# A change to a kernel

A Trainium2 kernel in raw Bass. Each change is traced through the code before it is run; then its result is given, and at the end why.

## The inputs

The reference program's inputs, by name, type and shape:

~~~text
x: float32 [16, 256, 512]
ctx_1024: float32 [16, 256, 512]
g_xattn: float32 [1]
g_ffn: float32 [1]
L0_xattn_igate_w: float32 [8, 1536]
L0_xattn_igate_b: float32 [8]
L0_xattn_fgate_w: float32 [8, 1536]
L0_xattn_fgate_b: float32 [8]
L0_xattn_ln_scale: float32 [512]
L0_ffn_router_w: float32 [16, 512]
L0_ffn_expert_gate: float32 [16, 512, 256]
L0_ffn_expert_up: float32 [16, 512, 256]
L0_ffn_expert_down: float32 [16, 256, 512]
L0_ffn_shared_gate: float32 [512, 512]
L0_ffn_shared_up: float32 [512, 512]
L0_ffn_shared_down: float32 [512, 512]
~~~

## The kernel

This version passes the check below. Parts that the changes do not touch are left out, as marked.

~~~python
from contextlib import ExitStack
import concourse.bass as bass
from concourse import mybir
F32 = mybir.dt.float32
F32R = mybir.dt.float32r
BF16 = mybir.dt.bfloat16
I32 = mybir.dt.int32
U32 = mybir.dt.uint32
ALU = mybir.AluOpType
ACT = mybir.ActivationFunctionType
AX_X = mybir.AxisListType.X
P = 128
B, S, D = 16, 256, 512
NH, DH = 8, 64
E, I = 16, 256
IS = 512
PARTS = ((0, 0), (0, 1), (1, 0))
FG = 32
TOPK = 2
T = B * S
ST = S // P
NT = T // P
DC = D // P
# ... lines 24 to 27 left out
QK_SCALE = DH ** -0.5
# ... lines 29 to 39 left out
PIECE = 512
RAW = 3
TRI = S + P
VW = DH + 1
# ... lines 44 to 47 left out
    def __init__(self, sem, per=1, start=0):
        self.sem, self.per, self.start = sem, per, start
    def upto(self, n, k=None):
        value = n * self.per + (self.per if k is None else k)
        if isinstance(value, int) and value <= 0:
            return 0
        return value + self.start
class Item:
    def __init__(self, i, offset):
        self.i, self.offset = i, offset
        self.n = i * 2 + offset
        self.half = i + offset // 2
        self.par = offset % 2
    def __add__(self, k):
        return Item(self.i, self.offset + k)
class Tile:
    def __init__(self, i, offset):
        self.i, self.offset = i, offset
        self.n = i * 8 + offset
        self.half = i * 4 + offset // 2
        self.lap4 = i * 2 + offset // 4
        self.lap8 = i + offset // 8
        self.par, self.four, self.eight = offset % 2, offset % 4, offset % 8
    def __add__(self, k):
        return Tile(self.i, self.offset + k)
def flamingo_kernel(nc, x, ctx_in, g_xattn, g_ffn, igate_w, igate_b, fgate_w, fgate_b, ln_scale,
# ... lines 74 to 84 left out
    with ExitStack() as stack:
# ... lines 86 to 89 left out
        bank = [stack.enter_context(nc.psum_tensor(f"bank{n}", [P, 512], F32)) for n in range(8)]
        TP, SM, MB, QK, HO, FF = bank[0], bank[1], bank[2:4], bank[4:6], bank[6], bank[7]
        GU = [FF, TP, FF, FF]
        row_columns = SM[:, 0:ST * (FG + NH)].rearrange("p (j n) -> p j n", j=ST)
        ident = sb("ident", [P, P])
        identb = sb("identb", [P, P], BF16)
# ... lines 96 to 98 left out
        mask_b = sb("mask_b", [P, P], BF16)
        head_sel = sb("head_sel", [P, NH, P], BF16)
# ... lines 101 to 117 left out
        area = [sb("area0", [P, EW]), sb("area1", [P, 2 * ST * NH * VW + 4 * TRI])]
        assert 2 * DC * S + ST * D == EW
# ... lines 120 to 123 left out
        xnT = area[0][:, 0:2 * DC * S].rearrange("p (a c s) -> p a c s", a=2, c=DC)
        ctxT = sb("ctxT", [P, 2, DC, S])
# ... lines 126 to 129 left out
        gates = sb("gates", [FG + NH, S])
        f_row = sb("f_row", [FG + NH, S])
        cum_row = f_row[0:NH, :]
        key_max_rest = sb("key_max_rest", [2 * FG + NH, S])
        key_max = key_max_rest[0:FG + NH, :]
        max_rest = key_max_rest[2 * FG:2 * FG + NH, :]
        logit_row = sb("logit_row", [E, S])
        key_log = sb("key_log", [P, 2, ST, NH])
        max_row = sb("max_row", [NH, S])
        max_mid = sb("max_mid", [2 * FG + NH, S], BF16)[2 * FG:2 * FG + NH, :]
        max_parts = sb("max_parts", [P, 2, S], BF16)
# ... lines 141 to 148 left out
        heads = area[0][:, 2 * DC * S:EW].rearrange("p (j d) -> p j d", j=ST)
# ... lines 150 to 158 left out
        rows = x2n[0:E].rearrange("p a j d -> p (a j) d")
        gate_rows, router_rows = rows[:, 0:3, :].rearrange("p a d -> p (a d)"), rows[:, 3, :]
        x2nT = sb("x2nT", [P, 2, DC, S], F32R)
# ... lines 162 to 177 left out
        silu_t = sb("silu_t", [P, S])
        sh_act = sb("sh_act", [P, 2, S])
        sh_actT = sb("sh_actT", [P, 2, SC, S], F32R)
# ... lines 181 to 203 left out
        act_t, act_g, act_a = (ctxT[:, :, k, :] for k in range(3))
# ... lines 205 to 222 left out
        h_rstd_made = event("h_rstd_made")
# ... lines 224 to 239 left out
        qk_made = event("qk_made", NH)
        max_spread = event("max_spread", NH)
        decay_made = event("decay_made", NH)
        c_made = event("c_made", NH)
        pv_made = event("pv_made", NH)
        norm_step = event("norm_step", 4 * NH // 2)
        heads_made = event("heads_made", NH // 2)
        post_step = event("post_step", 5 * ST)
        x2_made = event("x2_made", ST)
# ... lines 249 to 317 left out
        def _(sp):
# ... lines 319 to 324 left out
            def load_piece(e, k):
                to = raw[:, k % RAW, :]
                if k < DC:
                    for at, of in ((0, expert_gate), (I, expert_up)):
                        src = of[bass.ds(e, 1), k * P:(k + 1) * P, :].rearrange("a p i -> (a p) i")
                        sp.dma_start(to[:, at:at + I], src).then_inc(raw_in[k % RAW].sem, 16)
                else:
                    src = expert_down[bass.ds(e, 1), (k - DC) * P:(k - DC + 1) * P, :].rearrange("a p i -> (a p) i")
                    for at in (0, I):
                        sp.dma_start(to[:, at:at + I], src[:, at:at + I]).then_inc(raw_in[k % RAW].sem, 16)
# ... lines 335 to 346 left out
            def store_normed(b):
                sp.wait_ge(x2n_made.sem, x2n_made.upto(b.n))
                apart(sp)
                sp.wait_ge(normed_out[b.par].sem, normed_out[b.par].upto(b.half - 1))
# ... lines 351 to 353 left out
            def store_base(b):
                sp.wait_ge(base_made.sem, base_made.upto(b.n))
                apart(sp)
                sp.wait_ge(base_stored[b.par].sem, base_stored[b.par].upto(b.half - 1))
# ... lines 358 to 360 left out
            def step(t, more=True, x_more=True, pieces=True, first=False, last=False, route=True, rest=True):
                C, G, H = t + 3, t + -1, t + -2
                e = None if last else t.n + 1
                e_next = None if last else (0 if first == "end" else t.n + 2)
                if pieces:
                    for k in range(3):
                        next_piece(t, k, e, 0 if last else e_next)
# ... lines 368 to 373 left out
                if x_more:
                    sp.wait_ge(x_in[C.par].sem, x_in[C.par].upto(C.half - 1))
                    apart(sp)
                    if not isinstance(C.n, int) or C.n >= BASE:
                        sp.wait_ge(base_stored[C.par].sem, base_stored[C.par].upto(C.half - BASE // 2))
# ... lines 379 to 409 left out
            step(Item(0, B - 1), more=False, x_more=False, last=True)
# ... lines 411 to 454 left out
        def _(pool):
# ... lines 456 to 473 left out
            def other_constants():
                const(g.memset(identb[:], 0.0))
# ... lines 476 to 478 left out
                const(g.memset(mask_b[:], 0.0))
                const(g.memset(head_sel[:], 0.0))
                const(g.memset(v_aug[:], 1.0))
                const(g.memset(taken[:], 0.0))
                const(g.memset(max_parts[:], 0.0))
# ... lines 484 to 488 left out
                select(identb[:], 1.0, ALU.not_equal, 0, 1, [[-1, P]])
                select(before_b[:], 0.0, ALU.is_gt, 0, -1, [[1, P]])
                select(mask_b[:], MASK, ALU.is_ge, 0, -1, [[1, P]])
                for part in range(3):
                    select(head_sel[:], 1.0, ALU.not_equal, -32 * part, 1, [[-1, NH], [0, P]])
# ... lines 494 to 501 left out
            def values(b):
                pool.wait_ge(c_in[b.par].sem, c_in[b.par].upto(b.half))
                pool.wait_ge(pv_made.sem, pv_made.upto(b.n - 2))
                apart(pool)
                g.tensor_copy(v_aug[:, b.par, :, :, 0:DH],
# ... lines 507 to 527 left out
            def x2_stats(b):
                rstd(b, x2_var_made, x2_var, x2_rstd, x2_rstd_made)
# ... lines 530 to 534 left out
            def split_shared():
                for k in range(3):
# ... lines 537 to 540 left out
                    whole = slice(k * DC * D, (k + 1) * DC * D)
# ... lines 542 to 550 left out
            def piece(t, k):
                pool.wait_ge(piece_hi.sem, piece_hi.upto(t.n, k + 1))
                apart(pool)
                at = slice(k * PIECE, (k + 1) * PIECE)
                g.tensor_tensor(split[:, 1, at], raw[:, k % RAW, :], split[:, 0, at], ALU.subtract
                                ).then_inc(piece_lo.sem, 1)
# ... lines 557 to 561 left out
            def step(t, ahead=True, front=True, attend=True, route=True, rest=True):
                N, F, A, G, H = t + 2, t + 1, t, t + -1, t + -2
                if rest:
                    keep(H, 1)
                if attend:
                    piece(A, 0)
                if route:
                    h_stats(G)
                if attend:
                    piece(A, 1)
# ... lines 572 to 577 left out
                if attend:
                    piece(A, 2)
                if route:
                    x2_stats(G)
                if front:
                    values(F)
                if attend:
                    piece(A, 3)
                if rest and route:
                    scatter(H)
                if attend:
                    piece(A, 4)
                if route:
                    keep(G, 0)
                if attend:
                    piece(A, 5)
            def drain(G, H):
                keep(H, 1)
                h_stats(G)
                x2_stats(G)
# ... lines 598 to 614 left out
            step(Item(0, B - 1), ahead=False, front=False)
            drain(Item(0, B - 1), Item(0, B - 2))
            pad_rows()
            step(Item(0, B + 1), ahead=False, front=False, attend=False, route=False)
# ... lines 619 to 658 left out
        def _(act):
# ... lines 660 to 679 left out
            def turn_ctx(b, j):
                act.wait_ge(ctx_turned.sem, ctx_turned.upto(b.n, j + 1))
                act.wait_ge(qk_made.sem, qk_made.upto(b.n - 2))
                turn_out(j, ctxT[:, b.par]).then_inc(ctxT_made.sem, 1)
            def turn_x(b, j):
                act.wait_ge(xn_turned.sem, xn_turned.upto(b.n, j + 1))
                turn_out(j, xnT[:, b.par]).then_inc(xnT_made.sem, 1)
            def turn(b, j):
                act.wait_ge(x2_turned.sem, x2_turned.upto(b.n, j + 1))
                act.wait_ge(sh_made.sem, sh_made.upto(b.n - 1))
                turn_out(j, x2nT[:, 0]).then_inc(x2nT_made.sem, 1)
            def log_gates(b):
                act.wait_ge(f_abs_made.sem, f_abs_made.upto(b.n))
                s.activation(f_row[FG:, :], f_row[FG:, :], ACT.Exp, scale=-1.0).then_inc(f_exp_made.sem, 1)
                act.wait_ge(f_exp_made.sem, f_exp_made.upto(b.n))
                s.activation(f_row[FG:, :], f_row[FG:, :], ACT.Ln, bias=1.0).then_inc(f_ln_made.sem, 1)
# ... lines 696 to 699 left out
                             ).then_inc(floor_made.sem, 1)
            def head(b, h):
                act.wait_ge(key_made.sem, key_made.upto(b.n))
                act.wait_ge(max_spread.sem, max_spread.upto(b.n, h + 1))
                act.wait_ge(c_made.sem, c_made.upto(b.n, h - 1))
                k = h % 2
                s.activation(decay[:, k, 0:S], MB[k][:, 0:S], ACT.Exp,
                             bias=key_log[:, b.par, 0, h:h + 1], scale=-1.0)
                s.activation(decay[:, k, S:TRI], MB[k][:, S:TRI], ACT.Exp,
                             bias=key_log[:, b.par, 1, h:h + 1], scale=-1.0).then_inc(decay_made.sem, 1)
            def top(b):
                act.wait_ge(gap_made.sem, gap_made.upto(b.n))
                s.activation(gap_exp[:, :], gap[:, :], ACT.Exp).then_inc(gap_exp_made.sem, 1)
            def shared(b, m):
                act.wait_ge(sh_made.sem, sh_made.upto(b.n, m + 1))
                act.wait_ge(sh_silu_made.sem, sh_silu_made.upto(b.n, m))
                s.activation(silu_t[:, :], GU[m][:, 0:S], ACT.Tanh, scale=0.5).then_inc(sh_tanh_made.sem, 1)
            def keep(b, m):
                act.wait_ge(sh_act_made.sem, sh_act_made.upto(b.n, m + 1))
                act.wait_ge(sh_down_made.sem, sh_down_made.upto(b.n - 1))
                s.copy(sh_actT[:, 0, m, :], sh_act[:, m % 2, :]).then_inc(sh_hi_made.sem, 1)
            def piece(t, k):
                act.wait_ge(raw_in[k % RAW].sem, raw_in[k % RAW].upto(t.n * 2 + k // RAW))
                apart(act)
                if isinstance(t.n, int) and t.n == 0:
                    act.wait_ge(shared_in.sem, shared_in.upto(2))
                else:
                    act.wait_ge(piece_out[k].sem, piece_out[k].upto(t.n - 1))
                    apart(act)
                s.copy(split[:, 0, k * PIECE:(k + 1) * PIECE], raw[:, k % RAW, :]).then_inc(piece_hi.sem, 1)
            def pad_rows():
                act.wait_ge(pads_made.sem, pads_made.upto(0))
                for e in range(E // 2, 3 * E // 4):
                    row = act.value_load(pad_tab[0:1, e:e + 1], min_val=0, max_val=DUMP - P)
                    act.dma_start(routed[bass.ds(row, P), :], pad_meta[:, :]).then_inc(padded.sem, 16)
            def step(t, front=True, attend=True, route=True, rest=True):
# ... lines 736 to 785 stand in the diff
                    shared(G, 1)
                if front:
                    columns(F)
            def drain(G, H):
                keep(H, 1)
                shared(H, 2)
                keep(H, 2)
                top(H)
                shared(H, 3)
                keep(H, 3)
                turn(G, 0)
                turn(G, 1)
                top(G)
                shared(G, 0)
                keep(G, 0)
                shared(G, 1)
            step(Item(0, -1), attend=False, route=False, rest=False)
            step(Item(0, 0), route=False, rest=False)
            step(Item(0, 1), rest=False)
            step(Item(0, 2))
            with act.Fori(0, (B - 6) // 2) as i:
                step(Item(i, 3))
                step(Item(i, 4))
            step(Item(0, B - 3))
            step(Item(0, B - 2))
            step(Item(0, B - 1), front=False)
            drain(Item(0, B - 1), Item(0, B - 2))
            pad_rows()
            step(Item(0, B + 1), front=False, attend=False, route=False)
            def copy_x(t):
                act.wait_ge(xt_turned.sem, xt_turned.upto(t.n))
                s.copy(xtT[:, 0, t.par, :], bank[t.par][:, :]).then_inc(xtT_made.sem, 1)
            def tanh_gate(t):
                act.wait_ge(gu_made.sem, gu_made.upto(t.n))
                s.activation(act_t[:, t.par, :], bank[2 + t.par][:, 0:I], ACT.Tanh, scale=0.5
# ... lines 821 to 853 left out
        def _(pe):
            mm, tr = nc.tensor.matmul, nc.tensor.transpose
# ... lines 856 to 859 left out
            for c in range(DC):
                last = tr(SM[:, (3 * DC + c) * 16:(3 * DC + c + 1) * 16],
                          router_rows[:, c * P:(c + 1) * P], ident[0:E, 0:E])
            last.then_inc(wT_made.sem, 1)
            pe.wait_ge(wT_copied.sem, 7)
            def turn_tile(src):
                for c in range(DC):
                    last = tr(TP[:, c * P:(c + 1) * P], src[:, c * P:(c + 1) * P], ident[:, :])
                return last
            def turn(b, j, front):
                pe.wait_ge(x2n_made.sem, x2n_made.upto(b.n, j + 1))
                pe.wait_ge(x2lo_made.sem, x2lo_made.upto(b.n, j))
                if front:
                    pe.wait_ge(xnT_made.sem, xnT_made.upto(b.n + 2))
                else:
                    pe.wait_ge(xnT_made.sem, xnT_made.upto(B - 1))
                turn_tile(x2n[:, b.par, j, :]).then_inc(x2_turned.sem, 1)
            def turn_ctx(b, j):
                pe.wait_ge(c_in[b.par].sem, c_in[b.par].upto(b.half))
                pe.wait_ge(ctxT_made.sem, ctxT_made.upto(b.n, j))
                pe.wait_ge(xnT_made.sem, xnT_made.upto(b.n - 1))
                pe.wait_ge(x2lo_made.sem, x2lo_made.upto(b.n - 3))
                pe.wait_ge(sh_act_made.sem, sh_act_made.upto(b.n - 3, 2))
                turn_tile(cs_in[:, b.par, j, :]).then_inc(ctx_turned.sem, 1)
            def turn_x(b, j):
                pe.wait_ge(xn_made.sem, xn_made.upto(b.n, j + 1))
                pe.wait_ge(ctxT_made.sem, ctxT_made.upto(b.n))
                pe.wait_ge(xnT_made.sem, xnT_made.upto(b.n, j))
                turn_tile(xn[:, :]).then_inc(xn_turned.sem, 1)
            def gates_pe(b):
                pe.wait_ge(xnT_made.sem, xnT_made.upto(b.n))
                pe.wait_ge(ctxT_made.sem, ctxT_made.upto(b.n))
                pe.wait_ge(key_made.sem, key_made.upto(b.n - 1))
                for c in range(2 * DC):
                    src = (xnT if c < DC else ctxT)[:, b.par, c % DC, :]
                    last = mm(SM[0:FG + NH, 0:S], gate_wT[:, c, :], src, start=(c == 0), stop=(c == 2 * DC - 1))
                last.then_inc(gates_made.sem, 1)
            def columns(b, route):
                pe.wait_ge(pool_const.sem, POOL_CONSTS)
                pe.wait_ge(row_step.sem, row_step.upto(b.n, 5))
                if route:
                    pe.wait_ge(logits_made.sem, logits_made.upto(b.n - 2))
                else:
                    pe.wait_ge(gates_read.sem, gates_read.upto(b.n))
                apart(pe)
# ... lines 905 to 928 stand in the diff
                pe.wait_ge(v_made.sem, v_made.upto(b.n))
                if h % 2 == 0:
                    pe.wait_ge(heads_made.sem, heads_made.upto(b.n, h // 2))
                r = 2 * k * VW
                mm(HO[:, r:r + VW], cmat[:, k, 0:P], v_aug[:, b.par, 0, h, :], start=True, stop=True)
                mm(HO[:, r + VW:r + 2 * VW], cmat[:, k, P:S], v_aug[:, b.par, 0, h, :],
                   start=True, stop=False)
                mm(HO[:, r + VW:r + 2 * VW], cmat[:, k, S:TRI], v_aug[:, b.par, 1, h, :],
                   start=False, stop=True).then_inc(pv_made.sem, 1)
            def rank(b, front, attend):
                pe.wait_ge(chosen_made.sem, chosen_made.upto(b.n, 2))
                if front:
                    pe.wait_ge(gates_read.sem, gates_read.upto(b.n + 3))
                elif attend:
                    pe.wait_ge(key_made.sem, key_made.upto(b.n + 2))
                mm(SM[:, 0:E], before_b[:, :], chosen[:, 0, :], start=True, stop=False)
                mm(SM[:, 0:E], ones_b[:, :], taken[:, b.par, :], start=False, stop=True)
                mm(SM[:, E:2 * E], before_b[:, :], chosen[:, 1, :], start=True, stop=False)
                mm(SM[:, E:2 * E], ones_b[:, :], taken_mid[:, :], start=False, stop=True
                   ).then_inc(ranks_made.sem, 1)
            def router(b, front):
                pe.wait_ge(x2lo_made.sem, x2lo_made.upto(b.n))
                pe.wait_ge(place_step.sem, place_step.upto(b.n - 1, 1))
                if front:
                    pe.wait_ge(gates_read.sem, gates_read.upto(b.n + 2))
                for c in range(DC):
                    for p, (w_part, x_part) in enumerate(PARTS):
                        last = mm(SM[:, 0:S], router_wT[:, w_part, c, :], x2nT[:, x_part, c, :],
                                  start=(c + p == 0), stop=(c == DC - 1 and p == 2))
                last.then_inc(router_made.sem, 1)
            def logits_pe(b):
                pe.wait_ge(logit_row_made.sem, logit_row_made.upto(b.n))
                apart(pe)
                for j in range(ST):
                    last = tr(SM[:, j * E:(j + 1) * E], logit_row[:, j * P:(j + 1) * P], ident[0:E, 0:E])
                last.then_inc(logits_turned.sem, 1)
            def shared(b, m):
                pe.wait_ge(shared_in.sem, shared_in.upto(0))
                pe.wait_ge(x2lo_made.sem, x2lo_made.upto(b.n))
                if m == 0:
                    pe.wait_ge(base_made.sem, base_made.upto(b.n - 1))
                elif m > 1:
                    pe.wait_ge(sh_act_made.sem, sh_act_made.upto(b.n, 1 if m == 2 else 3))
                for at, w in ((0, sh_gate), (S, sh_up)):
                    for c in range(DC):
                        for p, (w_part, x_part) in enumerate(PARTS):
                            last = mm(GU[m][:, at:at + S], w[:, w_part, c, m * P:(m + 1) * P], x2nT[:, x_part, c, :],
                                      start=(c + p == 0), stop=(c == DC - 1 and p == 2))
                last.then_inc(sh_made.sem, 1)
            def shared_down(b, j):
                pe.wait_ge(sh_act_made.sem, sh_act_made.upto(b.n))
                if j:
                    pe.wait_ge(base_made.sem, base_made.upto(b.n, j))
                for m in range(SC):
                    pe.wait_ge(sh_lo_made.sem, sh_lo_made.upto(b.n, m + 1))
                    for p, (w_part, x_part) in enumerate(PARTS):
                        last = mm(FF[:, :], sh_actT[:, x_part, m, j * P:(j + 1) * P], sh_down[:, w_part, m, :],
                                  start=(m + p == 0), stop=(m == SC - 1 and p == 2))
                last.then_inc(sh_down_made.sem, 1)
            def count_rows(b):
                pe.wait_ge(chosen_made.sem, chosen_made.upto(B - 1))
                pe.wait_ge(place_step.sem, place_step.upto(B - 1, 1))
                mm(SM[:, 0:E], ones_b[:, :], taken[:, B % 2, :], start=True, stop=True).then_inc(counts_made.sem, 1)
# ... lines 992 to 1055 stand in the diff
                turn(G, 0, False)
                shared_down(H, 0)
                turn(G, 1, False)
                rank(H, False, False)
                router(G, False)
                shared_down(H, 1)
                logits_pe(G)
                rank(G, False, False)
                count_rows(G)
                shared(G, 0)
                shared(G, 1)
            step(Item(0, -1), attend=False, route=False, rest=False)
            step(Item(0, 0), route=False, rest=False)
            step(Item(0, 1), rest=False)
            step(Item(0, 2))
            with pe.Fori(0, (B - 6) // 2) as i:
                step(Item(i, 3))
                step(Item(i, 4))
            step(Item(0, B - 3))
            step(Item(0, B - 2))
            step(Item(0, B - 1), front=False)
            drain(Item(0, B - 1), Item(0, B - 2))
            pe.wait_ge(table_step.sem, TABLE_STEPS)
            tr(SM[0:1, 0:P], tile_info[:, 2:3], ident[:, :])
            tr(SM[0:1, P:2 * P], tile_info[:, 3:4], ident[:, :]).then_inc(tables_turned.sem, 1)
            step(Item(0, B + 1), front=False, attend=False, route=False)
            def turn_rows(n, t, k):
                pe.wait_ge(xt_in[k].sem, n)
                pe.wait_ge(xt_lo_made.sem, xt_lo_made.upto(t.n - 2))
                for c in range(DC):
                    last = tr(bank[t.par][:, c * P:(c + 1) * P], xt[:, k, c * P:(c + 1) * P], ident[:, :])
                last.then_inc(xt_turned.sem, 1)
            def expert_of(t):
                return pe.value_load(expert_tab[0:1, bass.ds(t.n, 1)], min_val=0, max_val=E - 1)
            def gate_up(t, e, slot):
                pe.wait_ge(expert_in.sem, e + 1)
                pe.wait_ge(xt_lo_made.sem, xt_lo_made.upto(t.n))
                pe.wait_ge(act_made.sem, act_made.upto(t.n - 2))
                for c in range(DC):
                    for p, (w_part, x_part) in enumerate(PARTS):
                        last = mm(bank[2 + t.par][:, :], xtT[:, x_part, t.par, c * P:(c + 1) * P],
                                  w_gu[:, bass.ds(slot, 1), w_part, c, :].rearrange("p a i -> p (a i)"),
                                  start=(c + p == 0), stop=(c == DC - 1 and p == 2))
                last.then_inc(gu_made.sem, 1)
            def turn_act(t):
                pe.wait_ge(act_made.sem, act_made.upto(t.n))
                pe.wait_ge(actT_made.sem, actT_made.upto(t.n - 1))
                for c in range(IC):
                    last = tr(bank[4][:, c * P:(c + 1) * P], act_a[:, t.par, c * P:(c + 1) * P], ident[:, :])
                last.then_inc(act_turned.sem, 1)
            def down(t):
# ... lines 1107 to 1109 left out
                for c in range(IC):
                    for p, (w_part, x_part) in enumerate(PARTS):
                        last = mm(bank[5 + t.par][:, :], act_aT[:, x_part, t.par, c * P:(c + 1) * P],
                                  w_dn[:, bass.ds(slot, 1), w_part, c, :].rearrange("p a i -> p (a i)"),
                                  start=(c + p == 0), stop=(c == IC - 1 and p == 2))
                last.then_inc(y_made.sem, 1)
# ... lines 1116 to 1139 left out
        def _(dve):
# ... lines 1141 to 1163 left out
            def stats(b):
                dve.wait_ge(x_in[b.par].sem, x_in[b.par].upto(b.half))
# ... lines 1166 to 1180 left out
            def read_gates(b):
                dve.wait_ge(gates_made.sem, gates_made.upto(b.n))
                for k in range(2):
                    rows = slice(k * FG, k * FG + NH)
                    v.tensor_scalar(gates[rows, :], SM[rows, 0:S], gate_bias[rows, :], None, ALU.add
                                    ).then_inc(gates_read.sem, 1)
                dve.wait_ge(gates_read.sem, gates_read.upto(b.n))
                v.scalar_tensor_tensor(f_row[FG:, :], gates[FG:, :], -1.0, gates[FG:, :], ALU.mult, ALU.max
                                       ).then_inc(f_abs_made.sem, 1)
            def rows(b):
# ... lines 1191 to 1195 left out
                v.tensor_tensor_scan(cum_row[:, :], one[FG:FG + NH, :].to_broadcast([NH, S]), f_row[FG:, :],
# ... lines 1197 to 1206 left out
                dve.wait_ge(max_spread.sem, max_spread.upto(b.n - 2))
                v.tensor_copy(max_parts[0:NH, b.par, :], max_row[:, :]).then_inc(row_step.sem, 1)
                dve.wait_ge(row_step.sem, row_step.upto(b.n, 6))
                v.tensor_tensor(max_rest[:, :], max_row[:, :], max_parts[0:NH, b.par, :], ALU.subtract
# ... lines 1211 to 1214 left out
                v.tensor_copy(max_parts[32:32 + NH, b.par, :], max_mid[:, :]).then_inc(row_step.sem, 1)
                v.tensor_tensor(max_parts[64:64 + NH, b.par, :], max_rest[:, :], max_mid[:, :],
                                ALU.subtract).then_inc(row_step.sem, 1)
            def columns(b):
                dve.wait_ge(columns_turned.sem, columns_turned.upto(b.n))
                dve.wait_ge(decay_made.sem, decay_made.upto(b.n - 2))
                v.tensor_copy(key_log[:, b.par], row_columns[:, :, 0:NH]).then_inc(key_made.sem, 1)
                v.tensor_copy(max_log[:, :, :], row_columns[:, :, FG:]).then_inc(key_made.sem, 1)
            def head(b, h):
                k = h % 2
                dve.wait_ge(qk_made.sem, qk_made.upto(b.n, h + 1))
                dve.wait_ge(decay_made.sem, decay_made.upto(b.n, h + 1))
                dve.wait_ge(pv_made.sem, pv_made.upto(b.n, h - 1))
                v.scalar_tensor_tensor(cmat[:, k, :], QK[k][:, 0:TRI], QK_SCALE, decay[:, k, :],
                                       ALU.mult, ALU.mult).then_inc(c_made.sem, 1)
            def out_pair(b, q):
                dve.wait_ge(pv_made.sem, pv_made.upto(b.n, 2 * q + 2))
                dve.wait_ge(floor_made.sem, floor_made.upto(b.n))
                pair = HO[:, 0:2 * ST * VW].rearrange("p (h j w) -> p h j w", h=2, w=VW)
                v.scalar_tensor_tensor(norm[:, :, :], pair[:, :, :, DH], -1.0,
                                       norm_floor[:, b.par, :, 2 * q:2 * q + 2].rearrange("p j h -> p h j"),
                                       ALU.mult, ALU.max).then_inc(norm_step.sem, 1)
                dve.wait_ge(norm_step.sem, norm_step.upto(b.n, 4 * q + 1))
                v.tensor_tensor(norm_abs[:, :, :], pair[:, :, :, DH], norm[:, :, :], ALU.max
                                ).then_inc(norm_step.sem, 1)
                dve.wait_ge(norm_step.sem, norm_step.upto(b.n, 4 * q + 2))
                v.tensor_scalar(norm_e[:, :, :], norm_abs[:, :, :], NORM_EPS, None, ALU.add
                                ).then_inc(norm_step.sem, 1)
                dve.wait_ge(norm_step.sem, norm_step.upto(b.n, 4 * q + 3))
                v.reciprocal(norm_inv[:, :, :], norm_e[:, :, :]).then_inc(norm_step.sem, 1)
                dve.wait_ge(norm_step.sem, norm_step.upto(b.n, 4 * q + 4))
                v.tensor_tensor(
                    heads[:, :, 2 * q * DH:(2 * q + 2) * DH].rearrange("p j (h d) -> p h j d", h=2),
                    pair[:, :, :, 0:DH], norm_inv[:, :, :].unsqueeze(3).to_broadcast([P, 2, ST, DH]),
                    ALU.mult).then_inc(heads_made.sem, 1)
# ... lines 1250 to 1264 left out
            def x2_add(b):
                dve.wait_ge(post_step.sem, post_step.upto(b.n, 3 * ST))
                dve.wait_ge(h_rstd_made.sem, h_rstd_made.upto(b.n))
                for j in range(ST):
                    v.scalar_tensor_tensor(base_tile(b, j), heads[:, j, :], h_rstd[:, j:j + 1],
                                           base_tile(b, j), ALU.mult, ALU.add
                                           ).then_inc(x2_made.sem, 1)
            def x2_stats(b):
                for j in range(ST):
                    dve.wait_ge(x2_made.sem, x2_made.upto(b.n, j + 1))
                    apart(dve)
                    v.bn_stats(x2_stat[:, j, :], base_tile(b, j)).then_inc(post_step.sem, 1)
                for j in range(ST):
                    dve.wait_ge(post_step.sem, post_step.upto(b.n, 3 * ST + j + 1))
                    apart(dve)
                    v.bn_aggr(x2_mv[:, j, :], x2_stat[:, j, :]).then_inc(post_step.sem, 1)
                dve.wait_ge(post_step.sem, post_step.upto(b.n))
                v.tensor_scalar(x2_var[:, :], x2_mv[:, :, 1], LN_EPS, None, ALU.add
                                ).then_inc(x2_var_made.sem, 1)
            def post_norm(b):
                dve.wait_ge(x2_rstd_made.sem, x2_rstd_made.upto(b.n))
                dve.wait_ge(normed_out[b.par].sem, normed_out[b.par].upto(b.half - 1))
                apart(dve)
                dve.wait_ge(x2_turned.sem, x2_turned.upto(b.n - 2))
                for j in range(ST):
                    v.tensor_scalar(x2n[:, b.par, j, :], base_tile(b, j), x2_mv[:, j, 0:1],
                                    x2_rstd[:, j:j + 1], ALU.subtract, ALU.mult).then_inc(x2n_made.sem, 1)
            def router(b):
                dve.wait_ge(router_made.sem, router_made.upto(b.n))
                v.tensor_copy(logit_row[:, :], SM[0:E, 0:S]).then_inc(logit_row_made.sem, 1)
# ... lines 1295 to 1298 left out
            def top(b):
# ... lines 1300 to 1333 left out
                dve.wait_ge(scattered[b.par].sem, scattered[b.par].upto(b.half - 1))
# ... lines 1335 to 1338 left out
                v.tensor_scalar(token[:, :], token[:, :], float(S), None, ALU.add).then_inc(token_made.sem, 1)
            def rank(b):
# ... lines 1341 to 1348 left out
                dve.wait_ge(place_step.sem, place_step.upto(b.n, 2))
                v.tensor_reduce(slot_f[:, :], place_pick[:, :, :], AX_X, ALU.add).then_inc(place_step.sem, 1)
                dve.wait_ge(place_step.sem, place_step.upto(b.n, 3))
                dve.wait_ge(scattered[b.par].sem, scattered[b.par].upto(b.half - 1))
                v.tensor_copy(slot_u[:, b.par, :], slot_f[:, :]).then_inc(slots_made.sem, 1)
            def shared(b, m):
                dve.wait_ge(sh_tanh_made.sem, sh_tanh_made.upto(b.n, m + 1))
                dve.wait_ge(sh_lo_made.sem, sh_lo_made.upto(b.n, m - 1))
                v.scalar_tensor_tensor(sh_act[:, m % 2, :], silu_t[:, :], 1.0, GU[m][:, 0:S], ALU.add, ALU.mult
                                       ).then_inc(sh_silu_made.sem, 1)
                dve.wait_ge(sh_silu_made.sem, sh_silu_made.upto(b.n, m + 1))
                v.scalar_tensor_tensor(sh_act[:, m % 2, :], sh_act[:, m % 2, :], 0.5, GU[m][:, S:2 * S],
                                       ALU.mult, ALU.mult).then_inc(sh_act_made.sem, 1)
            def turn(b, j):
                dve.wait_ge(x2nT_made.sem, x2nT_made.upto(b.n, j + 1))
                own = x2nT[:, :, :, j * P:(j + 1) * P]
                v.tensor_tensor(own[:, 1], TP[:, :].rearrange("p (c t) -> p c t", c=DC), own[:, 0], ALU.subtract
                                ).then_inc(x2lo_made.sem, 1)
            def shared_down(b, j):
                dve.wait_ge(sh_down_made.sem, sh_down_made.upto(b.n, j + 1))
                v.scalar_tensor_tensor(base_tile(b, j), FF[:, :], tanh_g[:, 1:2], base_tile(b, j),
                                       ALU.mult, ALU.add
                                       ).then_inc(base_made.sem, 1)
            steps = [0]
            def then(ins):
                steps[0] += 1
                ins.then_inc(table_step.sem, 1)
                dve.wait_ge(table_step.sem, steps[0])
            def count_rows(b):
                then(v.memset(zeros, 0.0))
                dve.wait_ge(counts_made.sem, counts_made.upto(0))
                then(v.tensor_copy(count[:, :], SM[:, 0:E]))
                then(v.tensor_tensor(pad_f[:, :], count[:, :], expert_row[:, :], ALU.add))
                v.tensor_copy(pad_tab[:, :], pad_f[0:1, :]).then_inc(pads_made.sem, 1)
            def step(t, ahead=True, front=True, attend=True, route=True, rest=True):
# ... lines 1384 to 1442 stand in the diff
                if route:
                    shared(G, 0)
                    keep_logits(G)
# ... lines 1446 to 1453 stand in the diff
                center(G)
                x2_add(G)
                x2_stats(G)
                top(H)
                shared(H, 3)
                post_norm(G)
                turn(G, 0)
                shared_down(H, 0)
                turn(G, 1)
                rank(H)
                router(G)
                shared_down(H, 1)
                keep_logits(G)
                top(G)
                rank(G)
                count_rows(G)
                shared(G, 0)
                shared(G, 1)
            stats(Item(0, 0))
            step(Item(0, -1), attend=False, route=False, rest=False)
            step(Item(0, 0), route=False, rest=False)
            step(Item(0, 1), rest=False)
            step(Item(0, 2))
            with dve.Fori(0, (B - 6) // 2) as i:
                step(Item(i, 3))
                step(Item(i, 4))
            step(Item(0, B - 3))
            step(Item(0, B - 2), ahead=False)
            step(Item(0, B - 1), ahead=False, front=False)
            drain(Item(0, B - 1), Item(0, B - 2))
            then(v.tensor_scalar(count_i[:, :], count[:, :], float(P - 1), None, ALU.add))
            then(v.tensor_scalar(tiles_i[:, :], count_i[:, :], P.bit_length() - 1, None,
                                 ALU.arith_shift_right))
            then(v.tensor_copy(tiles_f[:, :], tiles_i[:, :]))
            then(v.tensor_tensor_scan(tile_end[:, :], tiles_f[:, :], zeros[:, 0:E], 0.0, ALU.add, ALU.add))
# ... lines 1489 to 1504 left out
            step(Item(0, B + 1), ahead=False, front=False, attend=False, route=False)
# ... lines 1506 to 1547 left out
_OUTS = [((B, S, D), 'float32')]
# ... lines 1549 to 1566 left out
~~~

## The check

Each version is built for the chip and then run in the instruction-level simulator with its race detector on. The run must end, and the outputs must be finite and agree with the reference within bounds. A version can fail by a data race, a semaphore race, a deadlock, NaN or inf, wrong values, a read of memory that it has not written, or a refusal by the build. The simulator fills memory that was never written with NaN and refuses most reads of bytes that still belong to an earlier tile.

## Change 1, to the kernel above

~~~diff
--- before.py
+++ after.py
@@ -736,50 +736,46 @@
                 F, A, G, H = t + 1, t, t + -1, t + -2
                 if attend:
                     head(A, 0)
+                    head(A, 1)
                     piece(A, 0)
                 if rest:
                     keep(H, 1)
                     shared(H, 2)
-                if attend:
-                    head(A, 1)
+                if front:
+                    turn_ctx(F, 0)
+                if attend:
+                    head(A, 2)
+                    head(A, 3)
                     piece(A, 1)
-                if front:
-                    turn_ctx(F, 0)
                 if rest:
                     keep(H, 2)
                     shared(H, 3)
-                if attend:
-                    head(A, 2)
                 if front:
                     turn_ctx(F, 1)
                 if rest:
                     keep(H, 3)
                 if attend:
+                    head(A, 4)
+                    head(A, 5)
                     piece(A, 2)
-                    head(A, 3)
                 if front:
                     turn_x(F, 0)
-                if attend:
-                    head(A, 4)
-                    piece(A, 3)
-                if front:
                     turn_x(F, 1)
                 if rest and route:
                     top(H)
                 if attend:
-                    head(A, 5)
+                    head(A, 6)
+                    head(A, 7)
+                    piece(A, 3)
                     piece(A, 4)
                 if route:
                     turn(G, 0)
-                if attend:
-                    head(A, 6)
+                if front:
+                    log_gates(F)
+                if route:
+                    turn(G, 1)
+                if attend:
                     piece(A, 5)
-                if route:
-                    turn(G, 1)
-                if attend:
-                    head(A, 7)
-                if front:
-                    log_gates(F)
                 if route:
                     shared(G, 0)
                     keep(G, 0)
@@ -905,24 +901,25 @@
                 for j in range(ST):
                     last = tr(row_columns[:, j, :], key_max[:, j * P:(j + 1) * P], ident[0:FG + NH, 0:FG + NH])
                 last.then_inc(columns_turned.sem, 1)
-            def head(b, h):
-                k = h % 2
-                rows = slice(DH * (h % 2), DH * (h % 2) + DH)
-                c = h // 2
+            def pair(b, q):
                 pe.wait_ge(xnT_made.sem, xnT_made.upto(b.n))
                 pe.wait_ge(ctxT_made.sem, ctxT_made.upto(b.n))
                 pe.wait_ge(row_step.sem, row_step.upto(b.n))
-                pe.wait_ge(c_made.sem, c_made.upto(b.n, h - 1))
-                pe.wait_ge(decay_made.sem, decay_made.upto(b.n, h - 1))
-                mm(QK[k][:, 0:S], ctxT[rows, b.par, c, 0:P], xnT[rows, b.par, c, 0:S],
-                   start=True, stop=True)
-                mm(QK[k][:, S:TRI], ctxT[rows, b.par, c, P:S], xnT[rows, b.par, c, P:S],
-                   start=True, stop=True).then_inc(qk_made.sem, 1)
-                for at, n in ((0, S), (S, P)):
-                    mm(MB[k][:, at:at + n], head_sel[0:96, h, :], max_parts[0:96, b.par, S - n:S],
-                       start=True, stop=False)
-                    last = mm(MB[k][:, at:at + P], identb[:, :], mask_b[:, :], start=False, stop=True)
-                last.then_inc(max_spread.sem, 1)
+                pe.wait_ge(c_made.sem, c_made.upto(b.n, 2 * q))
+                pe.wait_ge(decay_made.sem, decay_made.upto(b.n, 2 * q))
+                for at, frm, n in ((0, 0, S), (S, P, P)):
+                    for k in range(2):
+                        half = slice(DH * k, DH * (k + 1))
+                        last = mm(QK[k][:, at:at + n], ctxT[half, b.par, q, frm:frm + P], xnT[half, b.par, q, S - n:S],
+                                  start=True, stop=True)
+                        if at:
+                            last.then_inc(qk_made.sem, 1)
+                for k in range(2):
+                    for at, n in ((0, S), (S, P)):
+                        mm(MB[k][:, at:at + n], head_sel[0:96, 2 * q + k, :], max_parts[0:96, b.par, S - n:S],
+                           start=True, stop=False)
+                        last = mm(MB[k][:, at:at + P], identb[:, :], mask_b[:, :], start=False, stop=True)
+                    last.then_inc(max_spread.sem, 1)
             def pv(b, h):
                 k = h % 2
                 pe.wait_ge(c_made.sem, c_made.upto(b.n, h + 1))
@@ -992,64 +989,55 @@
             def step(t, front=True, attend=True, route=True, rest=True):
                 F, A, G, H = t + 1, t, t + -1, t + -2
                 if attend:
-                    head(A, 0)
+                    pair(A, 0)
                 if rest:
                     shared(H, 2)
                 if attend:
-                    head(A, 1)
                     pv(A, 0)
+                    pv(A, 1)
                 if front:
                     turn_ctx(F, 0)
+                if attend:
+                    pair(A, 1)
                 if rest:
                     shared(H, 3)
                 if attend:
-                    head(A, 2)
-                    pv(A, 1)
+                    pv(A, 2)
+                    pv(A, 3)
                 if front:
                     turn_ctx(F, 1)
+                if attend:
+                    pair(A, 2)
                 if rest:
                     shared_down(H, 0)
-                if attend:
-                    head(A, 3)
                 if front:
                     turn_x(F, 0)
                 if attend:
-                    pv(A, 2)
-                    head(A, 4)
+                    pv(A, 4)
+                    pv(A, 5)
                 if front:
                     turn_x(F, 1)
                 if attend:
-                    pv(A, 3)
+                    pair(A, 3)
                 if rest:
                     shared_down(H, 1)
                 if front:
                     gates_pe(F)
                 if attend:
-                    head(A, 5)
+                    pv(A, 6)
+                    pv(A, 7)
                 if route:
                     turn(G, 0, front)
-                if attend:
-                    pv(A, 4)
-                    head(A, 6)
-                if route:
-                    turn(G, 1, front)
                 if rest and route:
                     rank(H, front, attend)
-                if attend:
-                    pv(A, 5)
-                    head(A, 7)
-                if route:
+                if route:
+                    turn(G, 1, front)
                     router(G, front)
                     shared(G, 0)
                     logits_pe(G)
-                if attend:
-                    pv(A, 6)
-                if route:
                     shared(G, 1)
                 if front:
                     columns(F, route)
-                if attend:
-                    pv(A, 7)
             def drain(G, H):
                 shared(H, 2)
                 shared(H, 3)
@@ -1384,59 +1372,57 @@
                 N, F, A, G, H = t + 2, t + 1, t, t + -1, t + -2
                 if attend:
                     head(A, 0)
+                    head(A, 1)
                 if route:
                     h_stats(G)
                 if rest:
                     shared(H, 2)
-                if attend:
-                    head(A, 1)
                 if route:
                     center(G)
+                    x2_add(G)
+                if attend:
+                    out_pair(A, 0)
+                if attend:
+                    head(A, 2)
+                    head(A, 3)
                 if ahead:
                     stats(N)
                 if rest:
                     shared(H, 3)
-                if attend:
-                    head(A, 2)
+                if route:
+                    x2_stats(G)
+                if attend:
+                    out_pair(A, 1)
                 if front:
                     norm_front(F, 0)
-                if route:
-                    x2_add(G)
-                if attend:
-                    out_pair(A, 0)
+                if attend:
+                    head(A, 4)
+                    head(A, 5)
+                if route:
+                    post_norm(G)
                 if rest:
                     shared_down(H, 0)
-                if attend:
-                    head(A, 3)
                 if front:
                     norm_front(F, 1)
-                if route:
-                    x2_stats(G)
-                if attend:
-                    head(A, 4)
-                    out_pair(A, 1)
-                if route:
-                    post_norm(G)
+                if attend:
+                    out_pair(A, 2)
                 if rest and route:
                     top(H)
+                if attend:
+                    head(A, 6)
+                    head(A, 7)
                 if rest:
                     shared_down(H, 1)
-                if attend:
-                    head(A, 5)
+                if front:
+                    read_gates(F)
                 if route:
                     turn(G, 0)
-                if front:
-                    read_gates(F)
-                if attend:
-                    head(A, 6)
-                if route:
-                    turn(G, 1)
                 if rest and route:
                     rank(H)
                 if attend:
-                    head(A, 7)
-                    out_pair(A, 2)
-                if route:
+                    out_pair(A, 3)
+                if route:
+                    turn(G, 1)
                     router(G)
                 if front:
                     rows(F)
@@ -1446,8 +1432,6 @@
                     shared(G, 1)
                 if front:
                     columns(F)
-                if attend:
-                    out_pair(A, 3)
             def drain(G, H):
                 h_stats(G)
                 shared(H, 2)
~~~

### Trace

1. Hunks in order.
 - ACT `step`: heads issued in couples, `piece(A, k)`, `turn_ctx`, `turn_x`, `turn`, `log_gates` moved among them. Touches MB, `decay`, TP, `split`, `f_row`.
 - PE `head(b, h)` becomes `pair(b, q)`: QK[0..1] (banks 4, 5), MB[0..1] (banks 2, 3), `qk_made`, `max_spread`; waits on `c_made` and `decay_made` at `2 * q`.
 - PE `step`: `pair`, `pv` twice, and `rank(H)` moved before `turn(G, 1)`. Touches HO, TP, SM, FF.
 - DVE `step`: heads coupled, `x2_add`, `x2_stats`, `post_norm`, `out_pair`, `read_gates`, `turn`, `rank` moved; the second hunk drops the trailing `out_pair(A, 3)`.

2. Slices in `pair`. With S = 256, P = 128: trip (0, 0, 256) gives `ctxT[half, ..., 0:128]` against `xnT[..., 0:256]` into QK[k] 0:256. Trip (256, 128, 128) gives `ctxT 128:256` against `xnT 128:256` into 256:384. These equal the removed lines. `half` is 0:64 for k = 0 and 64:128 for k = 1, the former `rows`; q replaces `h // 2`; `2 * q + k` is h. The values agree.

3. Counts in `pair`. Only `at` = 256 increments `qk_made`, once per k, k = 0 first. So head 2q waits for count 2q+1, which is QK[0]'s second matmul. The Trainium skill (TensorE) states that MATMULs complete in program order, so QK[0]'s first part and QK[1]'s first part are done too. `last.then_inc(max_spread.sem, 1)` stands inside the k loop: two per pair, eight per item, matching `event("max_spread", NH)`.

4. Can two row tiles now collide in a bank? k = 0 uses rows 0..63 and writes only QK[0]; k = 1 uses rows 64..127 and writes only QK[1]. The Trainium skill (PSUM) forbids different row tiles in one bank; here the banks are 4 and 5. Each `start=True` clears bits of its own bank, and no QK group accumulates. In MB, the first region is finished by `start=False` before the second region's `start=True`; nothing later adds to the first.

5. Is QK or MB overwritten while read? Pair 0 waits `c_made` to 8n, pair 1 to 8n+2, pair 3 to 8n+6, and `decay_made` likewise. DVE head 2q-1 is the last QK reader, ACT head 2q-1 the last MB reader. Both are covered. DVE reading QK[0] while PE finishes QK[1] involves different banks.

6. `cmat` and `decay` have two slots. DVE head h waits `pv_made.upto(b.n, h - 1)`: head 2 needs pv 0 done, head 3 needs pv 1. ACT head h waits `c_made` h-1: head 2 needs c 0. Slots are safe. HO: pv 2 waits `heads_made` 1, and pv 3 follows it on PE, so both wait for `out_pair(A, 0)`; across items pv 0 waits for all four pairs of the previous item.

7. Is `heads` overwritten too early? `out_pair(A, 0)` writes it; DVE now runs `h_stats(G)`, `center(G)`, `x2_add(G)` first, with the same adjacent order as before, so G's reads are issued before the write, and the write waits for `norm_step` increments issued after those reads. `x2_add` still precedes `x2_stats`, then `post_norm`.

8. First third for a cycle. DVE `x2_add(G)` needs `h_rstd_made` from Pool, after Pool `keep(H, 1)` and `piece(A, 0)`. ACT supplies piece 0 after heads 0, 1, which in this step need only pair 0; Pool `keep(H, 1)` needs ACT `keep(H, 1)`, which needs `sh_act_made` 2, from the previous step. PE pv 0, pv 1 need c 1, c 2, made before. `turn_ctx(F, 0)` precedes pair 1 on PE and head 2 on ACT. `out_pair(A, 0)` has pv 0, 1. DVE `shared(H, 2)` precedes heads 2, 3, so PE `shared(H, 3)` after pair 1 gets its `sh_act_made` 3.

9. Middle. `post_norm(G)` needs Pool `x2_stats(G)`, after Pool `piece(A, 2)`; ACT issues piece 2 after heads 4, 5, which need pair 2 and c 4. DVE heads 4, 5 precede `post_norm`. PE `shared_down(H, 0)` follows pair 2; ACT `keep(H, 3)` precedes head 4. `turn_x(F, 0)` needs `norm_front(F, 0)`, which DVE runs before head 4; pv 4 needs `heads_made` 2, from `out_pair(A, 1)`. `norm_front(F, 1)` precedes `out_pair(A, 2)`, whose pv 4, 5 stand before PE `turn_x(F, 1)`. ACT `top(H)` stands before head 6, and DVE `top(H)` before its head 6: no knot. Pool's lines 572 to 577 are left out; on the printed order nothing moves across them into a circle.

10. Last third. Pair 3 needs c 6 and decay 6. PE `shared_down(H, 1)` needs `base_made` 1 from DVE `shared_down(H, 0)`, earlier. `gates_pe(F)` then pv 6, 7 match DVE heads 6, 7, `read_gates(F)`. Could `scatter(H)` on Pool, before piece 4, hold up ACT `turn(G, 0)`, which is behind ACT piece 4? ACT piece 4 uses slot 4 % 3 = 1 and waits `raw_in`, not Pool piece 4 or `scatter`. Its load reuses the slot of piece 1, which Pool finished earlier; the body of `next_piece` is left out. So ACT reaches `turn(G, 0)`, DVE reaches `rank(H)`, and Pool goes on.

11. `log_gates(F)` on ACT before `turn(G, 1)`: `f_abs_made` comes from `read_gates(F)`, which DVE runs before `turn(G, 0)`. DVE `rank(H)` needs PE `rank(H)`, which follows only PE `turn(G, 0)`. DVE `turn(G, 1)` needs ACT, which needs PE `turn(G, 1)`, which waits x2lo 1 from DVE `turn(G, 0)`. All run forward.

12. SM bank: `gates_pe(F)` waits `key_made` of A; `rank(H)` waits `gates_read` of H+3 = F; `router(G)` waits `place_step` of H and `gates_read`; `columns(F)` waits `logits_made` of G. Order gates, rank, router, logits, columns is unchanged. TP: `turn` waits `xnT_made` of G+2 = F, `shared(G, 1)` waits x2lo of G, next `turn_ctx` waits x2lo and `sh_act_made` 2. FF: `shared(G, 0)` waits `base_made` of H.

13. Edge steps. Item -1 runs only front: `norm_front` 0, 1, `read_gates`, `rows`, `columns` in order with PE's. Item B-1 without front: `rank` falls to `key_made` of H+2 = A, `turn` to `xnT_made` of B-1. Item B+1 runs only `rest`. Each matches across engines.

14. No fault is found. The riskiest access is the paired write of QK[0] and QK[1], closed by `c_made.upto(b.n, 2 * q)` and the separate banks; the riskiest order is ACT piece 4 before `turn(G, 0)`, closed by piece 4 waiting only on its load and earlier output. The forecast is a pass, with some risk in the hidden SP lines.

Verdict before the run: it passes the check (chance of passing: 86 in 100).

### Result

The version passed the check.

## Why change 1 passed

A near version failed with a data race:

~~~text
RaceCondition: Single-core race (core 0)
READ(area0) without proper synchronization with prior op WRITE(area0) which is DVE instruction #99, but this READ is only synchronized with DVE instructions through #98.
Prior Instruction I-8178 : DVE TensorTensor wait:S[norm_step]>=20 out=[dt.float32@area0_set+2048:[[3072, 128], [64, 2], [512, 2], [1, 64]]] in=[dt.float32@bank6_set:[[512, 128], [65, 4], [1, 64]], dt.float32@norm_inv_set:[[4, 128], [1, 4], [0, 64]]] op=AluOpType.mult  update:S[heads_made]++1
[cut]
~~~

From that version to this one:

~~~diff
--- before.py
+++ after.py
@@ -1380,8 +1380,7 @@
                 if route:
                     center(G)
+                    x2_add(G)
                 if attend:
                     out_pair(A, 0)
-                if route:
-                    x2_add(G)
                 if attend:
                     head(A, 2)
~~~

The place most easily broken is `heads`, one buffer for all items, at offset `2 * DC * S` = 2048 in `area0`. `out_pair(A, 0)` overwrites its first 128 columns per row while `x2_add(G)` still needs item G's values. In this version `x2_add(G)` stands directly before `out_pair(A, 0)`, so the reads are issued first.

The near version had the two swapped. Its message names the write: a TensorTensor into `area0` at 2048, waiting `norm_step` >= 20 and updating `heads_made`. With 16 steps per item, 20 = 16 + 4, which is `out_pair` with q = 0 of item 1. The reader is cut; it is likely `x2_add` of item 0, which waits on `post_step` and `h_rstd_made` but not on item 1's `heads_made`. A wait there would not help: the old values would already be gone.

The rule comes from the code (a single buffer must be read before the next item writes it). The message adds that DVE queue order alone does not synchronise a read after a write; the Trainium skill (VectorE) says the same of the chip. In the passing order the hazard is write after read: the Trainium skill (PSUM) calls the VectorE queue strict FIFO, and the write also waits for four later `norm_step` increments.

The trace in hindsight. Step 7 decided it: it names the `heads` overwrite and closes it with `x2_add(G)` before `out_pair(A, 0)`. It also leans on the left-out body of `center`.

Step 11, "which follows only PE turn(G, 0)", is false: `gates_pe(F)`, `pv(A, 6)` and `pv(A, 7)` also stand before `rank` on PE. Step 13, "Item -1 runs only front", is false for DVE: `ahead` stays true, so `stats(N)` runs with N = 1. Neither alters the verdict.

Steps 9 and 10 rested on left-out Pool lines and the body of `next_piece`; the pass settles those doubts for the simulator only. Step 14 ranks the QK banks as riskiest, while the near run shows `heads`.

To carry over. When a reordering interleaves two pipeline items that share a single-slot buffer, check that every read of the older item's values is still issued before the newer item's first write, since a wait placed on the late read cannot bring the old values back.
